# Ordering and placement of the unread TensorE transposes into `o_bank`, with the matching `UNREAD` slot table

A Trainium2 kernel in raw Bass, reviewed for correctness before it was run.

## The reference

~~~python
import numpy as np
import jax
import jax.numpy as jnp
def _softmax(x, axis=-1):
    return jax.nn.softmax(x, axis=axis)
def _gelu(x):
    return jax.nn.gelu(x, approximate=True)
def _silu(x):
    return jax.nn.silu(x)
def _sigmoid(x):
    return jax.nn.sigmoid(x)
def _layernorm(x, axis=-1, eps=1e-05):
    m = jnp.mean(x, axis=axis, keepdims=True)
    v = jnp.var(x, axis=axis, keepdims=True)
    return (x - m) / jnp.sqrt(v + eps)
def _scatter_add(tgt, idx, src, axis=0):
    return tgt.at[idx].add(src)
def _segment_sum(src, seg, n):
    return jax.ops.segment_sum(src, seg, n)
kernel_name = 'mk_xattn_ffn_d1_seqx_r4_8b3185'
def setup_inputs(seed: int=0):
    np.random.seed(seed)
    _w = jnp.asarray
    def _rec_inputs():
        import jax
        import jax.numpy as jnp
        _rk = jax.random.key(seed)
        x = 7.22e-05 + 1 * jax.random.normal(jax.random.fold_in(_rk, 1), (4, 512, 512), jnp.float32)
        _lenS = 512 - jax.random.randint(jax.random.fold_in(_rk, 7), (4,), 0, max(1, 512 // 4) + 1, jnp.int32)
        _lenS2 = 512 - jax.random.randint(jax.random.fold_in(_rk, 8), (4,), 0, max(1, 512 // 4) + 1, jnp.int32)
        _ctx_512P = jax.random.normal(jax.random.fold_in(_rk, 11), (4, 16, 128), jnp.float32)
        _ctx_512c = jax.random.dirichlet(jax.random.fold_in(_rk, 511), 0.3 * jnp.ones((16,), jnp.float32), (4, 512))
        _ctx_512t = jnp.einsum('bsk,bkd->bsd', _ctx_512c, _ctx_512P)
        _ctx_512t = _ctx_512t * jax.lax.rsqrt(jnp.mean(jnp.square(_ctx_512t)) + 1e-12) * 0.953939
        ctx_512 = -0.000514642 + 1.00011 * (_ctx_512t + 0.3 * jax.random.normal(jax.random.fold_in(_rk, 611), (4, 512, 128), jnp.float32))
        return (x, ctx_512)
    x, ctx_512 = _rec_inputs()
    def _L0_xattn_setup():
        import jax, jax.numpy as jnp
        import numpy as np
        N_HEADS = 16
        N_KV_HEADS = 4
        ROPE_THETA = 10000.0
        EPS = 1e-05
        def _rms_norm(x, w):
            var = jnp.mean(x * x, axis=-1, keepdims=True)
            return x * jax.lax.rsqrt(var + EPS) * w
        def _rope_sin_cos(T, head_dim, dtype):
            inv_freq = 1.0 / ROPE_THETA ** (jnp.arange(0, head_dim, 2, dtype=jnp.float32) / head_dim)
            t = jnp.arange(T, dtype=jnp.float32)
            freqs = jnp.outer(t, inv_freq)
            emb = jnp.concatenate([freqs, freqs], -1)
            return (jnp.sin(emb).astype(dtype)[None, None], jnp.cos(emb).astype(dtype)[None, None])
        def _rotate_half(x):
            h = x.shape[-1] // 2
            x1, x2 = (x[..., :h], x[..., h:])
            return jnp.concatenate([-x2, x1], axis=-1)
        key = jax.random.key(seed)
        ks = jax.random.split(key, 6)
        B, T, C = (2, 512, 512)
        Ckv = C // N_HEADS * N_KV_HEADS
        return {'q': jax.random.normal(ks[0], (B, T, C), jnp.float32), 'k': jax.random.normal(ks[1], (B, T, Ckv), jnp.float32), 'v': jax.random.normal(ks[2], (B, T, Ckv), jnp.float32), 'q_norm_w': jnp.ones((C,), jnp.float32), 'k_norm_w': jnp.ones((Ckv,), jnp.float32), 'w_out': jax.random.normal(ks[3], (C, C), jnp.float32) * C ** (-0.5)}
    _L0_xattn_all = _L0_xattn_setup()
    _L0_xattn_in = {k: v for k, v in _L0_xattn_all.items() if k in ('q_norm_w', 'k_norm_w', 'w_out')}
    del _L0_xattn_all
    def _L0_ffn_setup():
        import jax, jax.numpy as jnp
        import numpy as np
        H = 512
        I = 256
        K = 8
        E = 128
        TOPK = 4
        EPS = 1e-08
        key = jax.random.key(seed)
        ks = jax.random.split(key, 10)
        s = 0.02
        return {'x': jax.random.normal(ks[0], (4, 512, H), jnp.float32), 'w_router': jax.random.normal(ks[1], (H, E), jnp.float32) * s, 'w_gate': jax.random.normal(ks[2], (H, K * I), jnp.float32) * s, 'w_up': jax.random.normal(ks[3], (H, K * I), jnp.float32) * s, 'w_down': jax.random.normal(ks[4], (I, H), jnp.float32) * s, 'amplitudes': jax.random.normal(ks[5], (E, K, 2), jnp.float32) * 0.1, 'expert_scale': jnp.ones((E,), jnp.float32), 'shared_w_gate': jax.random.normal(ks[6], (H, 2 * I), jnp.float32) * s, 'shared_w_up': jax.random.normal(ks[7], (H, 2 * I), jnp.float32) * s, 'shared_w_down': jax.random.normal(ks[8], (2 * I, H), jnp.float32) * s}
    _L0_ffn_all = _L0_ffn_setup()
    _L0_ffn_in = {k: v for k, v in _L0_ffn_all.items() if k in ('w_router', 'w_gate', 'w_up', 'w_down', 'amplitudes', 'expert_scale', 'shared_w_gate', 'shared_w_up', 'shared_w_down')}
    del _L0_ffn_all
    return {'x': x, 'ctx_512': ctx_512, 'L0_xattn_q_norm_w': _L0_xattn_in['q_norm_w'], 'L0_xattn_k_norm_w': _L0_xattn_in['k_norm_w'], 'L0_xattn_w_out': _L0_xattn_in['w_out'], 'L0_ffn_w_router': _L0_ffn_in['w_router'], 'L0_ffn_w_gate': _L0_ffn_in['w_gate'], 'L0_ffn_w_up': _L0_ffn_in['w_up'], 'L0_ffn_w_down': _L0_ffn_in['w_down'], 'L0_ffn_amplitudes': _L0_ffn_in['amplitudes'], 'L0_ffn_expert_scale': _L0_ffn_in['expert_scale'], 'L0_ffn_shared_w_gate': _L0_ffn_in['shared_w_gate'], 'L0_ffn_shared_w_up': _L0_ffn_in['shared_w_up'], 'L0_ffn_shared_w_down': _L0_ffn_in['shared_w_down']}
def reference(x, ctx_512, L0_xattn_q_norm_w, L0_xattn_k_norm_w, L0_xattn_w_out, L0_ffn_w_router, L0_ffn_w_gate, L0_ffn_w_up, L0_ffn_w_down, L0_ffn_amplitudes, L0_ffn_expert_scale, L0_ffn_shared_w_gate, L0_ffn_shared_w_up, L0_ffn_shared_w_down):
    import jax
    import jax.numpy as jnp
    def _L0_xattn_ref(q, k, v, q_norm_w, k_norm_w, w_out):
        import jax, jax.numpy as jnp
        import numpy as np
        N_HEADS = 16
        N_KV_HEADS = 4
        ROPE_THETA = 10000.0
        EPS = 1e-05
        def _rms_norm(x, w):
            var = jnp.mean(x * x, axis=-1, keepdims=True)
            return x * jax.lax.rsqrt(var + EPS) * w
        def _rope_sin_cos(T, head_dim, dtype):
            inv_freq = 1.0 / ROPE_THETA ** (jnp.arange(0, head_dim, 2, dtype=jnp.float32) / head_dim)
            t = jnp.arange(T, dtype=jnp.float32)
            freqs = jnp.outer(t, inv_freq)
            emb = jnp.concatenate([freqs, freqs], -1)
            return (jnp.sin(emb).astype(dtype)[None, None], jnp.cos(emb).astype(dtype)[None, None])
        def _rotate_half(x):
            h = x.shape[-1] // 2
            x1, x2 = (x[..., :h], x[..., h:])
            return jnp.concatenate([-x2, x1], axis=-1)
        B, T, C = q.shape
        hd = C // N_HEADS
        g = N_HEADS // N_KV_HEADS
        q = _rms_norm(q, q_norm_w)
        k = _rms_norm(k, k_norm_w)
        q = q.reshape(B, T, N_HEADS, hd).transpose(0, 2, 1, 3)
        k = k.reshape(B, T, N_KV_HEADS, hd).transpose(0, 2, 1, 3)
        v = v.reshape(B, T, N_KV_HEADS, hd).transpose(0, 2, 1, 3)
        sin, cos = _rope_sin_cos(T, hd, q.dtype)
        q = q * cos + _rotate_half(q) * sin
        k = k * cos + _rotate_half(k) * sin
        qg = q.reshape(B, N_KV_HEADS, g, T, hd)
        scale = 1.0 / jnp.sqrt(jnp.asarray(hd, q.dtype))
        scores = jnp.einsum('bgnqd,bgkd->bgnqk', qg, k) * scale
        causal = jnp.tril(jnp.ones((T, T), bool))
        scores = jnp.where(causal, scores, jnp.asarray(-1e+30, scores.dtype))
        attn = jax.nn.softmax(scores, axis=-1)
        out = jnp.einsum('bgnqk,bgkd->bgnqd', attn, v)
        out = out.reshape(B, N_HEADS, T, hd).transpose(0, 2, 1, 3).reshape(B, T, C)
        return out @ w_out.T
    def _L0_ffn_ref(x, w_router, w_gate, w_up, w_down, amplitudes, expert_scale, shared_w_gate, shared_w_up, shared_w_down):
        import jax, jax.numpy as jnp
        import numpy as np
        H = 512
        I = 256
        K = 8
        E = 128
        TOPK = 4
        EPS = 1e-08
        B, S, _ = x.shape
        T = B * S
        xt = x.reshape(T, H)
        probs = jax.nn.softmax(xt @ w_router, axis=-1)
        topk_p, topk_idx = jax.lax.top_k(probs, TOPK)
        topk_w = topk_p / (jnp.sum(topk_p, axis=-1, keepdims=True) + EPS)
        gate = (xt @ w_gate).reshape(T, K, I)
        up = (xt @ w_up).reshape(T, K, I)
        basis = jax.nn.silu(gate) * up
        p = amplitudes[..., 0] ** 2 + amplitudes[..., 1] ** 2
        mix = p / (jnp.sum(p, axis=-1, keepdims=True) + EPS)
        mix_sel = mix[topk_idx]
        mixed = jnp.einsum('tek,tki->tei', mix_sel, basis)
        down = jnp.einsum('tei,ih->teh', mixed, w_down)
        coeff = topk_w * expert_scale[topk_idx]
        out = jnp.einsum('teh,te->th', down, coeff)
        shared = jax.nn.silu(xt @ shared_w_gate) * (xt @ shared_w_up) @ shared_w_down
        out = out + shared
        return out.reshape(B, S, H)
    x = x + _L0_xattn_ref(_layernorm(x, axis=-1), ctx_512, ctx_512, L0_xattn_q_norm_w, L0_xattn_k_norm_w, L0_xattn_w_out)
    x = x + _L0_ffn_ref(_layernorm(x, axis=-1), L0_ffn_w_router, L0_ffn_w_gate, L0_ffn_w_up, L0_ffn_w_down, L0_ffn_amplitudes, L0_ffn_expert_scale, L0_ffn_shared_w_gate, L0_ffn_shared_w_up, L0_ffn_shared_w_down)
    return x
_drawn_inputs = setup_inputs
def setup_inputs(seed=0):
    import zlib
    import numpy as np
    out = dict(_drawn_inputs(seed))
    spreads = {'L0_xattn_q_norm_w': (1.0, 0.2),
     'L0_xattn_k_norm_w': (1.0, 0.2),
     'L0_ffn_expert_scale': (1.0, 0.6)}
    factors = {'L0_ffn_w_router': 8.0,
     'L0_ffn_w_gate': 4.757,
     'L0_ffn_w_up': 4.648,
     'L0_ffn_w_down': 4.638,
     'L0_ffn_amplitudes': 8.0,
     'L0_ffn_shared_w_gate': 3.042,
     'L0_ffn_shared_w_up': 2.96,
     'L0_ffn_shared_w_down': 2.981}
    for name, (base, spread) in spreads.items():
        noise = np.random.default_rng([zlib.crc32(name.encode()), seed]).standard_normal(out[name].shape)
        drawn = base * np.exp(spread * noise) if base else spread * noise
        out[name] = jnp.asarray(drawn.astype(out[name].dtype))
    for name, factor in factors.items():
        out[name] = (out[name] * factor).astype(out[name].dtype)
    return out
~~~

## The kernel before

This version failed with a data race:

~~~text
PsumBankConflict: PSUM bank conflict (core 0): DVE READ(o_bank) and the earlier PE WRITE(o_bank) both use PSUM bank 5, partitions 0-31, and nothing orders them: the earlier instruction is PE instruction #250 and engine DVE is only synchronized with PE instructions through #237. Two engines may not access one 2048-byte PSUM bank within the same 32-partition quadrant at the same time, reads included and whether or not their bytes overlap (here partitions 0-127 on PE and 0-127 on DVE): the bank is one single-ported RAM per partition and the hardware does not arbitrate. On trn2 the NEFF runs to completion and NRT reports TRAINIUM_NC_ERROR_TYPE_PSUM_COLLISION (NRT_EXEC_COMPLETED_WITH_ERR, code 1004), a colliding read can return corrupted data and a colliding Activation or DVE write is mostly dropped; measured for every pairing of a PE write, an Activation read or write and a DVE read or write in one block, clean across quadrants and across banks. Order the two with a semaphore wait, or put them on different banks. (neuron-cc's scheduler fences such pairs, in a pass concourse does not run; Tile serializes the accesses to each PSUM bank.)
Prior Instruction I-9817 :  PE Matmult out=[dt.float32@o_bank_set:[[512, 128], [1, 128]]] in=[dt.float32@ident_set:[[128, 128], [1, 128]], dt.float32@ident_set:[[128, 128], [1, 128]]] start_tensor_calc=True stop_tensor_calc=True is_transpose=True tile_size=(128, 128) tile_position=(0, 0) 
[cut]
~~~

Parts that the change does not touch are left out, as marked.

~~~python
import math
from contextlib import ExitStack
import concourse.bass as bass
from concourse import mybir
SPAN = ((7, 6), (4, 8), (4, 8), (4, 9))
FIRST, LAST = -40, 248
CORE = dict(split=-1, inverse=0, maxima=0, spread=1, second_pass=3, inverse_turn=5,
            values=(6, 8), high=1)
LEAD = dict(inverse=-1, spread=1, second_pass=4, inverse_turn=5, values=(9, None), high=0)
FIRST_TILES = dict(
    rope=(-34, -32, -20, -12, -7, 6, 8, 14, 19, 24), turn=(-17, -13, -8, -1, 6, 12, 15, 21, 29, 31),
    stack=((), (), (), (), (7, 7, 7, 13), (17, 29), (16, 18, 18, 19), (22,) * 4, (30,) * 4, (35,) * 4))
SECOND_TILES = dict(
    rope=(-21, -17, -13, -9, -5, -2, 0, 7, 12, 17), turn=(-16, -12, -6, -5, -1, 4, 8, 12, 17, 21),
    stack=((-14, -8), (-11, -11, -10, -9), (-5, -4, -3, -2), (1, 1, 2, 3), (5, 5, 6, 6),
           (7, 8), (9, 10, 11, 12), (13, 14, 15, 16), (18, 19, 20, 21), (24, 25, 26, 27)))
LATER_TILES = dict(
    rope=(-26, -19, -15, -12, -8, -5, -1, 7, 12, 17), turn=(-21, -15, -12, -9, -3, 4, 8, 12, 17, 21),
    stack=((-20, -16), (-14, -13, -12, -11), (-8, -7, -6, -5), (0, 1, 2, 3), (5, 5, 6, 6),
           (7, 8), (9, 10, 11, 12), (13, 14, 15, 16), (18, 19, 20, 21), (24, 25, 26, 27)))
THROUGH_DRAM = (5,)
OWN_PLACE = 6
ROPE_DVE = (0, 1, 2)
APART = 3
STACKED_IN_PAIR = (1,)
PREP = dict(key_squares=(-39, 4, -29, -10), key_scale=(-36, 5, -26, -7), query_scale=(-35, 7, -23, -6))
SPLIT, LAST_SPLIT = dict(high=(3, 2), low=(2, 1)), dict(high=(5, 4), low=(4, 3))
MOMENTS = (-39, -38, 4, 5, -33, -27, -13, -9)
CONTEXT, STORED = -46, 0
ROPE3 = (-33, -32, -15, -9)
START = (32, 56, 80, 104, 128, 152, 176, 200, 222)
UNREAD_FIRST = 26, 5, 4, 7
UNREAD_AFTER_TURN = {-17: (5, 4, 5), -13: (6, 5, 5, 4)}
UNREAD = {-5: dict(scores=12), 1: dict(scores=13), 5: dict(probabilities=10), 12: dict(probabilities=9),
          15: dict(scores=2, turn=5), 19: dict(inverse=3, scores=4, probabilities=4), 21: dict(scores=8),
          22: dict(scores=5), 24: dict(scores=2), 26: dict(probabilities=8), 28: dict(maxima=8), 32: dict(scores=6),
          36: dict(scores=5, turn=4), 38: dict(route=4, probabilities=4), 39: dict(route=6), 40: dict(maxima=7)}
ROUTER_SPLIT, DOWN_SPLIT = (33, 35), 62
HIGH_DVE, EARLIER_LOW, LATER_RESIDUAL = {1: 36}, {1: (3, 2)}, START[0] + 2
LOADS, XLOAD, SELECT = (-7, 2, -3), 8, 1
PROJECT, LATE, SHARED, DOWN, UNITS = 0, ((2, 6), (4, 7), (6, 9)), 8, 10, 12
TILE_AT = dict(scales=(1, 3), normalize=(2, 4), turn_x=(3, 5), route=(6, 7))
PAIR_AT = dict(choose=8, keep=9, coefficients=9, turn_choice=10, mix=12)
BEFORE_AT = dict(turn_down=(8, 9))
def filler_slots():
    table = {}
    for p, start in enumerate(START):
        for i in range(2):
            if p < len(START) - 1:
                table[start + PROJECT + i] = "project", "wo", 2 * p + i
                table[start + SHARED + i] = "unit", 8, 2 * p + i
                for w in range(6):
                    table[start + UNITS + 2 * w + i] = "unit", w, 2 * p + i
            if p:
                for at, w in LATE:
                    table[start + at + i] = "unit", w, 2 * p - 2 + i
                table[start + DOWN + i] = "down", "ws", 2 * p - 2 + i
    return table
def attention_and_mixture_kernel(nc, x, ctx_in, q_norm_w, k_norm_w, w_out, w_router, w_units, w_down,
                                 shared_w_down, amplitudes, expert_scale, rope, out):
    F32, F32R, BF16 = mybir.dt.float32, mybir.dt.float32r, mybir.dt.bfloat16
    ALU, ACT, AX = mybir.AluOpType, mybir.ActivationFunctionType, mybir.AxisListType
    P = 128
    B, T, C = x.shape
    KVW = ctx_in.shape[2]
    D = rope.shape[3]
    HALF = D // 2
    KV = KVW // D
    G = C // D // KV
    TT = T // P
    NT = B * TT
    KC = C // P
    NC = B * KV
    NH = NC * G
    NE = w_router.shape[2]
    NW = w_units.shape[0]
    I = w_units.shape[3] // 2
    NK = amplitudes.shape[1]
    NS = NW - NK
    KD, KS = w_down.shape[1], shared_w_down.shape[1]
    ND = KD + KS
    DW = ND // 2 * P
    PARTS = (0, 1), (2, 3)
    TOPK = 4
    EPS = 1e-5
    EPS_FFN = 1e-8
    SCALE = 1.0 / math.sqrt(D)
    FAR = 1e30
    MAXROW = 3 * D
    ROWS = MAXROW + 2
    H = 2
    TH = TT // H
    Q = T // H
    NU = NC * H
    QR, KR, SR, AR, PR, XR, WR = 3, 6, 3, 4, 4, 3, 3
    NB = KV + 1
    W8, W9 = NK, NK + 1
    U0 = 3
    POOL_LOW = (3,)
    f32 = lambda ap: ap.bitcast(F32)
    heads = lambda ap: ap.rearrange("p t (h d) -> p t h d", d=D)
    def xt(g):
        return g % (XR * TT)
    common = ExitStack()
    with common:
        def sb(name, shape, dt=F32):
            return common.enter_context(nc.sbuf_tensor(name, shape, dt))
        x1 = sb("x1", [P, XR * TT, C])
        ct = sb("ct", [P, 2, TT, KVW])
        rope_t = sb("rope_t", [P, 2, TT, D])
        csq = sb("csq", [P, 2, 2, 2, TH, D])
        rw_b, r2_b = sb("rw_b", [P, TH, P]), sb("r2_b", [P, TH, P])
# ... lines 113 to 118 left out
        q_st, k_st = sb("q_st", [ROWS, QR, G, Q], F32R), sb("k_st", [ROWS, KR, T], F32R)
        pr, scores = sb("pr", [P, PR, G * Q]), sb("scores", [P, AR, T])
        mx, sums, rinv = (sb(n, [P, 2, TH, G]) for n in ("mx", "sums", "rinv"))
        mhl, m_t = sb("mhl", [P, 2, TH, 2 * G], F32R), sb("m_t", [2 * G, Q], F32R)
        rrep, r_t = sb("rrep", [P, TH, P]), sb("r_t", [P, 2, Q])
        o_h = sb("o_h", [P, KV, T], F32R)
        mask_qk = sb("mask_qk", [P, T])
        ident = sb("ident", [P, P])
        w_h, wd_h = sb("w_h", [P, WR, KC, 2 * I], F32R), sb("wd_h", [P, KD, C], F32R)
        t_h, t_l = sb("t_h", [P, KC, T], F32R), sb("t_l", [P, KC, T], F32R)
        xn = sb("xn", [P, C])
        with ExitStack() as before:
            early = before.enter_context(nc.sbuf_tensor("early", [P, 2, G, TH * (TH + 1) // 2 * P], F32))
        macc, hs8, hs9 = sb("macc", [P, TT, I]), sb("hs8", [P, 2, I]), sb("hs9", [P, 2, I])
        th, gb = sb("th", [P, 2, I]), sb("gb", [P, 2, I])
        with ExitStack() as before:
            r3 = before.enter_context(nc.sbuf_tensor("r3", [P, 2, TH * G, 3, D], F32))
            rw_v, r2_v = (before.enter_context(nc.sbuf_tensor(n, [P, TH, P], F32)) for n in ("rw_v", "r2_v"))
# ... lines 137 to 145 left out
        def in_place(names, dt):
            with ExitStack() as stack:
                shapes = [P, WR, KC, 2 * I], [P, KD, C], [P, KC, 2 * NE], [P, KV, T]
                return [stack.enter_context(nc.sbuf_tensor(n, shape, dt)) for n, shape in zip(names, shapes)]
        w_l, wd_l, rt_w, o_l = in_place(("w_l", "wd_l", "rt_w", "o_l"), F32R)
        w_raw, wd_raw, rt_raw, att = in_place(("w_raw", "wd_raw", "rt_raw", "att"), F32)
        def bank(name, banks=1):
            return common.enter_context(nc.psum_tensor(name, [P, 512 * banks], F32))
        pair = bank("pair", 2)
        s_bank = [bank(f"s{i}") for i in range(SR)]
        o_bank = bank("o_bank")
        u_bank = [bank("u0"), bank("u1")]
        turned_copy = nc.dram_tensor("turned_copy", [H * NB, 2, D, G, Q], F32).ap()
        def sem(name):
            return common.enter_context(nc.semaphore(name))
# ... lines 161 to 188 left out
        s_pb, s_ex, s_sel, s_pv = (sem(n) for n in ("pass_b", "exp", "exp_masked", "value_product"))
        s_att, s_oh, s_ol = sem("attended"), sem("out_high"), sem("out_low")
        s_proj, s_x1 = sem("projected"), sem("residual")
        s_ampq, s_mixs = sem("amp_step"), sem("mix_table")
# ... lines 193 to 237 left out
        def maxima_in(s, first):
            u = of_later_span(s, "maxima")
            return u if u is not None and (u < H * KV) == first else None
        def of_span(s, name):
# ... lines 242 to 308 left out
        def splits(s, name):
            def ahead_of(i):
                if name == "low" and i in EARLIER_LOW:
                    return EARLIER_LOW[i]
                return (SPLIT if i < len(chunks) - 1 else LAST_SPLIT)[name]
            return [(i, k) for i, at in enumerate(chunk_slot) for ks, ahead in zip(((0, 1), (2, 3)), ahead_of(i))
                    if s == at - ahead for k in ks]
# ... lines 316 to 404 left out
        def weights_split(i, k):
            if k in POOL_LOW:
                return s_wlp, i * len(POOL_LOW) + sum(j in POOL_LOW for j in range(k + 1))
            return s_wl, i * (KC - len(POOL_LOW)) + sum(j not in POOL_LOW for j in range(k + 1))
        def high_made(i, k):
            if i in HIGH_DVE:
# ... lines 411 to 428 left out
        def short_products(s):
            found = []
            if (u := of_span(s, "inverse_turn")) is not None:
                found.append(("inverse", u))
            if (g := mixture(s, "route")) is not None:
                found.append(("route", g))
            found += [("scores", u * G * TH + m) for u, m in first_pass_tiles(s)[:1] if not apart(u * G * TH + m)]
            if (u := maxima_in(s, first=True)) is not None:
                found.append(("maxima", u - KV))
            for n in tiles_in(s, "turn"):
                if n > U0:
                    found.append(("turn", n))
            found += [("scores", u * G * TH + m) for u, m in first_pass_tiles(s)[1:] if not apart(u * G * TH + m)]
            if (u := maxima_in(s, first=False)) is not None:
                found.append(("maxima", u - KV))
            if (p := routing(s, "turn_choice")) is not None:
                found.append(("choice", p))
# ... lines 446 to 453 left out
        short_no = {f: i for i, f in enumerate(shorts)}
        short_read = dict(maxima=s_mout, turn=s_tl, inverse=s_rout, scores=s_max, x=s_txl, route=s_lg,
                          choice=s_cfo, mix=s_wt, down=s_dl)
        def short(kind, i):
# ... lines 458 to 468 left out
        def scores_bank(i):
            return u_bank[i // APART % 2] if apart(i) else short("scores", i)
        def scores_free(i):
            if not apart(i):
                return short_free("scores", i)
            return (s_max, i - 2 * APART + 1) if apart(i - 2 * APART) else stacks_read[False]
        def masked_scores(u, m):
            h, j, t, i = span(u)[1], m // TH, m % TH, u * G * TH + m
            if u < KV:
                return early[:, u % 2, j, t * (t + 1) // 2 * P:(t + 1) * (t + 2) // 2 * P]
            return scores[:, i % AR, 0:(h * TH + t + 1) * P]
        def load_chunk(e, i):
            p, w = chunks[i]
# ... lines 482 to 487 left out
        def sync_engine(e):
# ... lines 489 to 556 left out
            for s in slots:
                for n in tiles_in(s - STORED, "turn"):
                    if through_dram(n):
                        store_turned(n)
                for i in range(WR, len(chunks)):
                    if s == chunk_slot[i - WR] + 2:
                        load_chunk(e, i)
# ... lines 564 to 576 left out
                if s == LOADS[2]:
                    first_weights()
                if (u := of_later_span(s, "maxima")) is not None:
                    rows(u)
                if s - 1 in fillers and fillers[s - 1][0] == "down":
# ... lines 582 to 591 left out
        def pool_engine(e):
            e.memset(half_neg[:], -0.5).then_inc(s_small, 1)
            e.memset(ident[:], 0.0)
            e.memset(lg[:, :, :, NE:NE + 8], -1.0)
            e.memset(top4[:], -1.0).then_inc(s_sent, 1)
            e.memset(mask_qk[:], 0.0).then_inc(s_zero, 1)
            e.wait_ge(s_zero, 1)
            e.affine_select(out=ident[:], in_=ident[:], compare_op=ALU.not_equal, fill=1.0, base=0,
                            pattern=[[-1, P]], channel_multiplier=1)
            tri = mask_qk[:, T - P:T]
# ... lines 602 to 753 left out
        def scalar_engine(e):
# ... lines 755 to 763 left out
            def turned_high(n):
                e.wait_ge(s_turn, n + 1)
                for m in [m for m in range(U0 + 1, n) if m % 2 == n % 2 and OWN_PLACE not in (m, n)][-1:]:
                    for s, v in turned_read(m):
                        e.wait_ge(s, v)
                e.activation(turned(n)[0], short("turn", n)[:, 0:Q], ACT.Copy).then_inc(s_th, 1)
            def stacked_high(n):
                for i, (turned, done) in enumerate(((s_turn_a, s_th_a), (s_turn, s_th))):
# ... lines 772 to 774 left out
            def maxima_out(u):
                e.wait_ge(s_mt, u - KV + 1)
                if u > KV:
                    e.wait_ge(*max_rows(u - 1))
                e.activation(m_t[:], short("maxima", u - KV)[0:2 * G, 0:Q], ACT.Copy).then_inc(s_mout, 1)
            def row_sum(u, m):
                h, j, t, i = span(u)[1], m // TH, m % TH, u * G * TH + m
# ... lines 782 to 787 left out
            def inverse_out(u):
                e.wait_ge(s_rt1, u + 1)
                if u >= 2:
                    e.wait_ge(s_att, u - 1)
                e.activation(r_t[:, u % 2, :], short("inverse", u)[:, 0:Q], ACT.Copy).then_inc(s_rout, 1)
            def exponential(u, k):
# ... lines 794 to 802 left out
            def out_high(u):
                b, h, kv = span(u)
                e.wait_ge(s_att, u + 1)
                e.activation(o_h[:, kv, h * Q:(h + 1) * Q], att[:, kv, h * Q:(h + 1) * Q], ACT.Copy).then_inc(s_oh, 1)
            def normalize(n):
# ... lines 808 to 821 left out
            def logits_low(g):
                e.wait_ge(s_route, g + 1)
                if g >= 4:
                    e.wait_ge(s_prob, g // 2 - 1)
                e.activation(ex[:, g // 2 % 2, g % 2, :], short("route", g)[:, NE:2 * NE], ACT.Copy).then_inc(s_lgl, 1)
            def router_exp(p):
                r = p % 2
# ... lines 829 to 851 left out
            e.wait_ge(s_mask, 1)
            e.activation(k_st[MAXROW:ROWS, :, :], ident[MAXROW:ROWS, 0:1].unsqueeze(2).broadcast_to([ROWS - MAXROW, KR, T]),
                         ACT.Identity, scale=0.0, bias=1.0).then_inc(s_ones, 1)
            def high(n):
# ... lines 856 to 859 left out
            for s in slots:
                if (u := maxima_in(s, first=True)) is not None:
                    maxima_out(u)
                for u in attended_before(s):
                    out_high(u)
                for n in tiles_in(s, "turn"):
                    high(n)
                if (u := of_span(s, "inverse_turn")) is not None:
                    inverse_out(u)
                if s - 1 in fillers and fillers[s - 1][0] == "unit":
                    tanh(fillers[s - 1])
                if (g := mixture(s, "route")) is not None:
                    logits_low(g)
                if (g := mixture(s, "normalize")) is not None:
# ... lines 874 to 899 left out
        def vector_engine(e):
# ... lines 901 to 985 left out
            def turned_low(n):
                e.wait_ge(s_th, n + 1)
                high, low = turned(n)
                e.tensor_tensor(low, short("turn", n)[:, 0:Q], f32(high), ALU.subtract
                                ).then_inc(s_tl, 1)
            def stacked_low(n):
# ... lines 992 to 1024 left out
            def attended(u):
# ... lines 1026 to 1029 left out
                if hb >= H:
                    e.wait_ge(s_proj, (hb - H + 1) * TH)
                e.tensor_tensor(att[:, kv, h * Q:(h + 1) * Q], o_bank[:, u % 2 * Q:(u % 2 + 1) * Q],
                                r_t[:, u % 2, :], ALU.mult).then_inc(s_att, 1)
            def residual(f):
                n = f[2]
# ... lines 1036 to 1075 left out
            def logits(g):
                p, r = g // 2, g // 2 % 2
                e.wait_ge(s_lgl, g + 1)
                if p >= 2 and g % 2 == 0:
                    e.wait_ge(s_coef, p - 1)
                e.tensor_tensor(lg[:, r, g % 2, 0:NE], short("route", g)[:, 0:NE], ex[:, r, g % 2, :], ALU.add).then_inc(s_lg, 1)
                if g % 2:
                    e.wait_ge(s_lg, g + 1)
# ... lines 1084 to 1155 left out
                e.wait_ge(s_ga, n + 1)
                e.scalar_tensor_tensor(to, th[:, n % 2, :], scale, gate_v, ALU.mult, ALU.mult).then_inc(s_gb, 1)
            def down_low(g, k):
                e.wait_ge(s_dh, 2 * g + k + 1)
                e.tensor_tensor(d_l[:, g % 2, k * DW:(k + 1) * DW], short("down", 2 * g + k)[:, 0:DW],
                                f32(d_h[:, g % 2, k * DW:(k + 1) * DW]), ALU.subtract).then_inc(s_dl, 1)
            def finish(f):
                g = f[2]
                xs = x1[:, xt(g), :]
                e.wait_ge(s_down, g + 1)
                e.tensor_tensor(xs, xs, u_bank[filler_no[f] % 2][:], ALU.add).then_inc(s_done, 1)
            def low(n):
                if n <= U0:
                    stacked_low(n)
                else:
                    turned_low(n)
            evict = dict(unit=gate, project=residual, down=finish)
            for s in slots:
                for u, m in first_pass_tiles(s)[:1]:
                    row_max(u, m)
                for n in tiles_in(s, "turn"):
                    low(n)
                for i, at in HIGH_DVE.items():
                    if s == at:
                        for k in range(KC):
                            weights_high(i, k)
                if s - 1 in fillers and s != LATER_RESIDUAL:
                    evict[fillers[s - 1][0]](fillers[s - 1])
                if s == DOWN_SPLIT:
                    for k in range(KD):
                        down_weights_low(k)
                if s == START[0]:
                    mixture_table()
                for u, m in first_pass_tiles(s)[1:]:
                    row_max(u, m)
                if s == LATER_RESIDUAL:
                    residual(fillers[s - 1])
                if (p := routing(s, "keep")) is not None:
                    keep_largest(p)
                if (p := routing(s, "choose")) is not None:
                    choose(p)
                if (hb := of_half(s, "key_squares")) is not None:
                    key_squares(hb)
                if (p := routing(s, "mix")) is not None:
                    token_weights(p)
                if (u := of_later_span(s, "split")) is not None:
                    maxima_split(u)
                for n in tiles_in(s, "rope"):
                    if rope_on_dve(n):
                        rope(n)
                for n in range(U0 + 1):
                    if s == ROPE3[n]:
                        rope_stacked(n)
                if s == ROUTER_SPLIT[1]:
                    router_low()
                if (g := mixture(s, "turn_x")) is not None:
                    x_low(g)
                if (g := mixture(s, "route")) is not None:
                    logits(g)
                if (g := turned_down(s)) is not None:
                    for k in range(2):
                        down_low(g, k)
                if (p := routing(s, "coefficients")) is not None:
                    coefficients(p)
                for u in value_block(s):
                    attended(u)
                for g in moments_in(s):
                    moments(g)
                if (u := of_span(s, "inverse")) is not None:
                    inverse(u)
                for i, k in splits(s, "low"):
                    if k not in POOL_LOW:
                        weights_low(i, k)
        def tensor_engine(e):
            p_free = [stacks_read[True]] if STACKED_IN_PAIR else [(s_mask, 1)]
            valued = []
            def unread(count):
                half = len(valued) % 2
                if len(valued) > 1:
                    e.wait_ge(s_att, len(valued) - 1)
                for _ in range(count):
                    e.transpose(o_bank[:, half * Q:half * Q + P], ident[:], ident[:])
            def unread_in(s, place):
                if count := UNREAD.get(s, {}).get(place, 0):
                    unread(count)
            def turn_in(n):
                e.wait_ge(*roped(n))
                e.wait_ge(s_mask, 1)
                e.wait_ge(*short_free("turn", n))
                bank = short("turn", n)
                for t in range(TH):
                    last = e.transpose(bank[:, t * P:(t + 1) * P], r1_b[:, n % 2, t, :], ident[:])
                last.then_inc(s_turn, 1)
            def turn_stacked(n):
                e.wait_ge(*roped(n))
                e.wait_ge(s_mask, 1)
                for i, done in enumerate((s_turn_a, s_turn)):
                    e.wait_ge(*stack_free(n, i))
                    for j in range(2):
                        for t in range(TH):
                            copies = r3[:, n % 2, t * G + 2 * i + j].rearrange("p c d -> p (c d)")
                            last = e.transpose(stack_banks(n)[i][0:MAXROW, j * Q + t * P:j * Q + (t + 1) * P], copies, ident[:])
                    last.then_inc(done, 1)
            def maxima_turn(u):
                e.wait_ge(s_mlo, u - KV + 1)
                e.wait_ge(*short_free("maxima", u - KV))
                bank = short("maxima", u - KV)
                for t in range(TH):
                    last = e.transpose(bank[0:2 * G, t * P:(t + 1) * P], f32(mhl[:, u % 2, t, :]), ident[:])
                last.then_inc(s_mt, 1)
            def inverse_turn(u):
                e.wait_ge(s_rrep, u + 1)
                e.wait_ge(*short_free("inverse", u))
                bank = short("inverse", u)
                for t in range(TH):
                    last = e.transpose(bank[:, t * P:(t + 1) * P], rrep[:, t, :], ident[:])
                last.then_inc(s_rt1, 1)
            def pass_a(u, m):
                b, h, kv = span(u)
                j, t, i = m // TH, m % TH, u * G * TH + m
                w = max((h * TH + t + 1) * P, 2 * P)
                for s, v in keys_in(u):
                    e.wait_ge(s, v)
                e.wait_ge(*queries_in(u, j))
                e.wait_ge(*scores_free(i))
                e.matmul(scores_bank(i)[:, 0:w], q_st[0:MAXROW, u % QR, j, t * P:(t + 1) * P],
                         k_st[0:MAXROW, (b * KV + kv) % KR, 0:w], start=True, stop=True).then_inc(s_pa, 1)
            def turn_probabilities(u, k):
                e.wait_ge(s_sum, (u + 1) * G * TH)
                e.wait_ge(*p_free[0])
                w = Q - seen(u, k)
                for j in range(G):
                    for t in range(k, TH):
                        at = j * w + t * P - seen(u, k)
                        last = e.transpose(pair[:, at:at + P], masked_scores(u, j * TH + t)[:, k * P:(k + 1) * P], ident[:])
                last.then_inc(s_pb, 1)
                p_free[0] = (s_ex, step_no(u, k) + 1)
            def pass_b(u, k):
                b, h, kv = span(u)
                e.wait_ge(*max_rows(u))
                e.wait_ge(s_ones, 1)
                e.wait_ge(*p_free[0])
                w = Q - seen(u, k)
                n = T // w
                for i in range(G // n):
                    dst = pair[:, i * T:(i + 1) * T].rearrange("p (j n) -> p j n", j=n)
                    last = e.matmul(dst, k_st[:, (b * KV + kv) % KR, k * P:(k + 1) * P],
                                    q_st[:, u % QR, i * n:(i + 1) * n, Q - w:Q], start=True, stop=True)
                last.then_inc(s_pb, 1)
                p_free[0] = (s_ex, step_no(u, k) + 1)
            def value_products(spans):
                for u in spans:
                    b, h, kv = span(u)
                    if u >= 2:
                        e.wait_ge(s_att, u - 1)
                    for k in range(steps(u)):
                        n, w = step_no(u, k), Q - seen(u, k)
                        end = (u % 2 + 1) * Q
                        e.wait_ge(*probable(u, k))
                        for j in range(G):
                            last = e.matmul(o_bank[j * D:(j + 1) * D, end - w:end], ct[:, b % 2, k, kv * D:(kv + 1) * D],
                                            pr[:, n % PR, j * w:(j + 1) * w], start=(k == 0), stop=(k == steps(u) - 1))
                last.then_inc(s_pv, sum(steps(u) for u in spans))
            def turn_x(n):
                e.wait_ge(s_xn, n + 1)
                e.wait_ge(*short_free("x", n))
                bank = short("x", n)
                for k in range(KC):
                    last = e.transpose(bank[:, k * P:(k + 1) * P], xn[:, k * P:(k + 1) * P], ident[:])
                last.then_inc(s_xt, 1)
            def route(n):
                cols = slice(n % TT * P, (n % TT + 1) * P)
                e.wait_ge(s_txl, n + 1)
                e.wait_ge(s_rtl, 1)
                e.wait_ge(*short_free("route", n))
                bank = short("route", n)
                for k in range(KC):
                    for m, t in enumerate((t_h, t_l)):
# ... lines 1334 to 1336 left out
            def turn_choice(p):
# ... lines 1338 to 1340 left out
                for t in range(2):
                    last = e.transpose(bank[:, t * P:(t + 1) * P], cf[:, t, 0:NE], ident[:])
                last.then_inc(s_cft, 1)
            def mix(p):
# ... lines 1345 to 1351 left out
            def turn_down(g):
# ... lines 1353 to 1358 left out
                for h in range(2):
                    e.wait_ge(*short_free("down", 2 * g + h))
                    bank = short("down", 2 * g + h)
                    for k in range(ND // 2):
                        last = e.transpose(bank[:, k * P:(k + 1) * P], blocks[h * (ND // 2) + k], ident[:])
                    last.then_inc(s_dt, 1)
            def project(f, part):
# ... lines 1366 to 1394 left out
                if part == 1:
                    last.then_inc(s_unit, 1)
            def down(f, part):
                g = f[2]
                i, n = chunk_no[g // 2, "ws"], filler_no[f]
                if part == 0:
                    e.wait_ge(s_dl, 2 * g + 2)
                    e.wait_ge(s_wdl, KD)
                    e.wait_ge(*evicted(order[n - 2]))
                for k in range(part * ND // 2, (part + 1) * ND // 2):
                    if k < KD:
                        wh, wl = wd_h[:, k, :], wd_l[:, k, :]
                    else:
                        if g % 2 == 0:
                            e.wait_ge(*weights_split(i, k - KD))
                        wh, wl = w_h[:, i % WR, k - KD, :], w_l[:, i % WR, k - KD, :]
                    rows = slice(k * P, (k + 1) * P)
                    for m, (dd, ww) in enumerate(((d_h, wh), (d_h, wl), (d_l, wh))):
                        last = e.matmul(u_bank[n % 2][:], dd[:, g % 2, rows], ww, start=(k == 0 and m == 0),
                                        stop=(k == ND - 1 and m == 2))
                if part == 1:
                    last.then_inc(s_down, 1)
            def turn(n):
                if n <= U0:
                    turn_stacked(n)
                else:
                    turn_in(n)
            def probabilities(u, k):
                if u < KV:
                    turn_probabilities(u, k)
                else:
                    pass_b(u, k)
            product = dict(unit=unit, project=project, down=down)
            e.wait_ge(s_mask, 1)
            unread(UNREAD_FIRST[0])
            e.wait_ge(s_agg, TH)
            unread(UNREAD_FIRST[1])
            e.wait_ge(s_ktab_v, 1)
            unread(UNREAD_FIRST[2])
            e.wait_ge(s_rs_v, 1)
            unread(UNREAD_FIRST[3])
            for s in slots:
                unread_in(s, "inverse")
                if (u := of_span(s, "inverse_turn")) is not None:
                    inverse_turn(u)
                unread_in(s, "route")
                if (g := mixture(s, "route")) is not None:
                    route(g)
                unread_in(s, "scores")
                for u, m in first_pass_tiles(s)[:1]:
                    pass_a(u, m)
                unread_in(s, "maxima")
                if (u := maxima_in(s, first=True)) is not None:
                    maxima_turn(u)
                unread_in(s, "turn")
                for n in tiles_in(s, "turn"):
                    turn(n)
                if s == FIRST_TILES["turn"][0]:
                    unread(UNREAD_AFTER_TURN[s][0])
                    e.wait_ge(s_rc_v, 2)
                    unread(UNREAD_AFTER_TURN[s][1])
                    e.wait_ge(s_rs_v, 2)
                    unread(UNREAD_AFTER_TURN[s][2])
                if s == FIRST_TILES["turn"][1]:
                    unread(UNREAD_AFTER_TURN[s][0])
                    e.wait_ge(s_rs_v, 3)
                    unread(UNREAD_AFTER_TURN[s][1])
                    e.wait_ge(s_tl_a, 1)
                    unread(UNREAD_AFTER_TURN[s][2])
                    e.wait_ge(s_tl, 1)
                    unread(UNREAD_AFTER_TURN[s][3])
                if s in fillers:
                    product[fillers[s][0]](fillers[s], 0)
                if (spans := value_block(s)):
                    value_products(spans)
                    valued.extend(spans)
                for u, m in first_pass_tiles(s)[1:]:
                    pass_a(u, m)
                if (u := maxima_in(s, first=False)) is not None:
                    maxima_turn(u)
                if (p := routing(s, "turn_choice")) is not None:
                    turn_choice(p)
                if (g := mixture(s, "turn_x")) is not None:
                    turn_x(g)
                if (p := routing(s, "mix")) is not None:
                    mix(p)
                unread_in(s, "probabilities")
                if (step := second_pass_step(s)) is not None:
                    probabilities(*step)
                if (g := turned_down(s)) is not None:
                    turn_down(g)
                if s in fillers:
                    product[fillers[s][0]](fillers[s], 1)
        with nc.Block() as block:
            @block.sync
            def _(e):
                sync_engine(e)
            @block.gpsimd
            def _(e):
                pool_engine(e)
            @block.scalar
            def _(e):
                scalar_engine(e)
            @block.vector
            def _(e):
                vector_engine(e)
            @block.tensor
            def _(e):
                tensor_engine(e)
def _rope_tables(length, width):
    import numpy as np
    exponent = np.arange(0, width, 2, dtype=np.float32) / np.float32(width)
    inv_freq = (np.float32(1.0) / np.power(np.float32(10000.0), exponent)).astype(np.float32)
    freqs = np.outer(np.arange(length, dtype=np.float32), inv_freq).astype(np.float32)
    cos, sin = np.cos(freqs), np.sin(freqs)
    return np.stack([np.concatenate([cos, cos], -1), np.concatenate([-sin, sin], -1)]).astype(np.float32)
def _layout(inputs):
    import numpy as np
    def rows(a):
        return a.reshape(-1, 128, a.shape[1]).transpose(1, 0, 2)
    take = lambda name: np.asarray(inputs[name])
    amplitudes = take("L0_ffn_amplitudes")
    k = amplitudes.shape[1]
    gate, up = take("L0_ffn_w_gate"), take("L0_ffn_w_up")
    width = gate.shape[1] // k
    gate = np.concatenate([gate, take("L0_ffn_shared_w_gate")], 1)
    up = np.concatenate([up, take("L0_ffn_shared_w_up")], 1)
    units = np.stack([rows(np.concatenate([gate[:, w:w + width], up[:, w:w + width]], 1))
                      for w in range(0, gate.shape[1], width)])
    rope = _rope_tables(512, 32).reshape(2, -1, 128, 32).transpose(2, 0, 1, 3)
    named = [("x", take("x")), ("ctx", take("ctx_512")), ("q_norm_w", take("L0_xattn_q_norm_w")),
             ("k_norm_w", take("L0_xattn_k_norm_w")), ("w_out_t", rows(take("L0_xattn_w_out").T)),
             ("w_router", rows(take("L0_ffn_w_router"))), ("w_units", units),
             ("w_down", rows(take("L0_ffn_w_down"))), ("shared_w_down", rows(take("L0_ffn_shared_w_down"))),
             ("amplitudes", amplitudes), ("expert_scale", take("L0_ffn_expert_scale")),
             ("rope", rope)]
    return [(name, np.ascontiguousarray(a)) for name, a in named]
def kernel(**inputs):
    import concourse.bacc as bacc
    from concourse.bass_utils import run_bass_kernel_spmd
    nc = bacc.Bacc("TRN2", target_bir_lowering=False, num_devices=1, dynamic_dma_scratch_size=1024)
    arrays, args = {}, []
    for name, a in _layout(inputs):
        arrays[f"in_{name}"] = a
        args.append(nc.dram_tensor(f"in_{name}", a.shape, mybir.dt.from_np(a.dtype),
                                   kind="ExternalInput").ap())
    shape = arrays["in_x"].shape
    args.append(nc.dram_tensor("out", shape, mybir.dt.float32, kind="ExternalOutput").ap())
    attention_and_mixture_kernel(nc, *args)
    r = run_bass_kernel_spmd(nc, [arrays], core_ids=[0])
    return r.results[0]["out"]
~~~

## The change

The kernel fills TensorE's idle gaps with transposes of `ident` whose results nobody reads, so that the array stays busy while real operands are still being made. They are written into `o_bank`, the PSUM bank of the attention value products. This version holds each such group until VectorE has evacuated every span whose value product has been issued, and always writes columns `0:P`. One group, in slot 38 before `route`, is dropped from the table.

~~~diff
--- before.py
+++ after.py
@@ -33,9 +33,9 @@
 UNREAD_AFTER_TURN = {-17: (5, 4, 5), -13: (6, 5, 5, 4)}
 UNREAD = {-5: dict(scores=12), 1: dict(scores=13), 5: dict(probabilities=10), 12: dict(probabilities=9),
           15: dict(scores=2, turn=5), 19: dict(inverse=3, scores=4, probabilities=4), 21: dict(scores=8),
           22: dict(scores=5), 24: dict(scores=2), 26: dict(probabilities=8), 28: dict(maxima=8), 32: dict(scores=6),
-          36: dict(scores=5, turn=4), 38: dict(route=4, probabilities=4), 39: dict(route=6), 40: dict(maxima=7)}
+          36: dict(scores=5, turn=4), 38: dict(probabilities=4), 39: dict(route=6), 40: dict(maxima=7)}
 ROUTER_SPLIT, DOWN_SPLIT = (33, 35), 62
 HIGH_DVE, EARLIER_LOW, LATER_RESIDUAL = {1: 36}, {1: (3, 2)}, START[0] + 2
 LOADS, XLOAD, SELECT = (-7, 2, -3), 8, 1
 PROJECT, LATE, SHARED, DOWN, UNITS = 0, ((2, 6), (4, 7), (6, 9)), 8, 10, 12
@@ -1227,15 +1227,14 @@
                     if k not in POOL_LOW:
                         weights_low(i, k)
         def tensor_engine(e):
             p_free = [stacks_read[True]] if STACKED_IN_PAIR else [(s_mask, 1)]
-            valued = []
+            value_spans_begun = [0]
             def unread(count):
-                half = len(valued) % 2
-                if len(valued) > 1:
-                    e.wait_ge(s_att, len(valued) - 1)
+                if value_spans_begun[0]:
+                    e.wait_ge(s_att, value_spans_begun[0])
                 for _ in range(count):
-                    e.transpose(o_bank[:, half * Q:half * Q + P], ident[:], ident[:])
+                    e.transpose(o_bank[:, 0:P], ident[:], ident[:])
             def unread_in(s, place):
                 if count := UNREAD.get(s, {}).get(place, 0):
                     unread(count)
             def turn_in(n):
@@ -1466,9 +1465,9 @@
                 if s in fillers:
                     product[fillers[s][0]](fillers[s], 0)
                 if (spans := value_block(s)):
                     value_products(spans)
-                    valued.extend(spans)
+                    value_spans_begun[0] = spans[-1] + 1
                 for u, m in first_pass_tiles(s)[1:]:
                     pass_a(u, m)
                 if (u := maxima_in(s, first=False)) is not None:
                     maxima_turn(u)
~~~

## The check

The check is the build for the chip, then a run in the instruction-level simulator with its race detector on. The run must end, and the outputs must be finite and agree with the reference within bounds. The ways it can end:

A. it passes
B. a data race: two accesses to the same memory (SBUF, PSUM or DRAM) that nothing orders, a PSUM bank conflict among them
C. a semaphore race: a wait that different increments can meet, or an increment or clear that is not ordered with a wait and can change what the wait sees
D. deadlock or hang: instructions wait on each other for ever, whether the build finds the cycle, the simulator stops, or the run times out
E. NaN or inf turns up in an output or on the way
F. wrong values: finite, but they differ from the reference by more than the check allows
G. a read of memory that was never written or still holds another tile's data, or an access out of bounds
H. the build refuses the kernel: no space, an operand or instruction that the hardware rules do not allow, or a check of the builder such as low-precision accumulation
I. the chip stops the program with an error

## The review, before the run

**`o_bank`: unread writes against VectorE reads (the earlier fault).** The only reader shown is `attended(u)`, which ends in `.then_inc(s_att, 1)`. The old code waited for `len(valued) - 1` and wrote the other half, so the newest span could still be read from the same bank and quadrants. Using the other columns did not help: the Trainium skill's PSUM page says collisions go by bank and 32-partition quadrant, whatever the columns.

`value_spans_begun[0] = spans[-1] + 1` followed by `e.wait_ge(s_att, value_spans_begun[0])` now demands every issued span. After spans 0 and 1 the wait is 2, where it used to be 1. Before any value product there is no wait, and no read of the bank can be pending.

**Next read after an unread write.** `attended` of a later span follows that span's `s_pv` increment. `value_products` attaches it to its last matmul, which comes after the unread transposes in TensorE's program order. The old report fits this: VectorE was synchronized through #237, the unread write was #250, and the read belonged to the span already finished. No such read can remain outstanding now.

**Lost data and accumulation bits.** Columns `0:P` belong to the even half. The wait means that half is already in `att`. No unread group sits inside `value_products`, so no accumulation is cut. Each span's `k == 0` matmuls use `start=True` in each 32-partition block, so bits left by the transposes do not matter.

**Deadlock.** The stricter wait needs `attended` of the newest span. That needs `s_pv`, already issued by TensorE, the inverse through `inverse_out`, and VectorE's earlier program. The schedule helpers are cut. Reading `SPAN` as lengths of 7 for the first four spans and 6 for the next four, and `values` as offsets by half, value blocks fall at 9, 16, 23, 30 and 36.
- The inverse turns fall at 5, 12, 19, 26 and 33, each before its value block.
- Slot 12 and 15 groups need `s_att` 1; slots 19 to 22 need 2; slots 24 to 28 need 3; slots 32 and 36 need 4; slots 38 to 40 need 5.
- The tightest is slot 24 after a block at 23. VectorE's slot 23 needs TensorE work of slot 23 or earlier, so no cycle forms.
- Should a block share a slot with a `probabilities` group, `turn_down` and the second half of a filler follow the group among slot work VectorE could need. `turn_down` begins after `START[1]`, well past slot 40, and filler eviction is one slot late.
- The extra `s_proj` wait in `attended` starts at `hb >= H`, which is span 8, after the last unread group.

**Value products against the previous span's read.** `value_products` waits only for `s_att >= u - 1`, so span u-1 may look unprotected. In the early slots the new unread waits cover it. Later, four or more slots lie between blocks, and `pass_a`, where it stands between them, likely waits through `scores_free` on `s_max` from row maxima that VectorE runs after that `attended`. This path is unchanged, but it deserves the least trust because the helpers are not visible.

**Semaphores.** The shown `s_att` increment comes from one engine, by one, in span order; a `>=` wait has one meaning. `spans` is already iterated twice, so it is a sequence, and `spans[-1]` is valid if it ascends, as `attended` assumes.

**Shapes, initialization, build.** `o_bank[:, 0:P]` is 128×128 fp32 inside one bank, the same transpose form as before. `ident` is covered by `e.wait_ge(s_mask, 1)` before the first group. No allocation changes.

**Numerics.** No real operand or result changes; dropping the slot 38 group removes only unread work.

Chances: A 84%, B 7%, C 1%, D 4%, E 0.5%, F 2%, G 0.5%, H 0.5%, I 0.5%.

Forecast: A.

## The result

The version passed the check. It also gave the right result on a Trainium2 chip.

## Why

**What the two runs show.** The earlier version stopped on a PSUM bank conflict. A VectorE read of `o_bank` was not ordered against an earlier TensorE write whose operands were both `ident`, so the write was an `unread` transpose. The new version passed. Its only differences are the wait in `unread`, the columns that `unread` writes, and one group dropped from `UNREAD`.

**Unread writes after a read.** The reader shown is `attended(u)`, which reads `o_bank` and ends in `.then_inc(s_att, 1)`. The old `unread` waited for `len(valued) - 1`, and only `if len(valued) > 1`. With one span issued it waited for nothing, and with two it waited for one, so this wait never covered the newest span's read.

Writing the other half's columns gave no protection. The report names partitions 0-127 on both sides and says a conflict does not depend on overlapping bytes. The new code sets `value_spans_begun[0] = spans[-1] + 1` and waits `e.wait_ge(s_att, value_spans_begun[0])`. After span u the wait is u + 1, which is met only when span u itself has been read.

**Reads after unread writes.** The next span's read must follow that span's `last.then_inc(s_pv, ...)`. That increment sits on a matmul that TensorE issues after the unread group. The wait lines of `attended` are left out, and the clean run supports this order.

**Lost results.** Writing always to `o_bank[:, 0:P]` is safe because the wait covers every issued span. With the old wait, the fixed columns could have overwritten an even span not yet read (not run). The first value matmul in each quadrant has `start=(k == 0)`, so bits that the transposes set add nothing to a result.

**No cycle from the stricter wait.** In a TensorE slot, the groups named `inverse`, `route`, `scores`, `maxima` and `turn` come before `value_products(spans)`, and `probabilities` comes after it. The counter is raised only after `value_products` has issued its matmuls. The waiter is therefore always later in TensorE's order than the `s_pv` increment that `attended` needs. That alone does not exclude a cycle: the inverse and VectorE's earlier program must not need TensorE work behind the group either. The review argued this by slots, and the run ended.

Raising the counter before the products, with a group between the two, would have been a deadlock (not run). TensorE would wait on `s_att` for a span whose `s_pv` increment stood later in its own stream.

**The off-by-one.** `spans[-1]` without `+ 1` would wait for u instead of u + 1. For single-span blocks that is the old count again, and the old run failed with it.

**Value products against the previous span's read.** As for `s_att`, `value_products` itself waits only for at least u - 1. By the review's slot counts, an unread group that waits for span u - 1 stands between the early blocks. Later blocks must be ordered through other waits. The run found no conflict, but the helpers that would show the path are left out.

**What is not settled.** No run separates the three edits, so whether the slot 38 `route` group would have passed is not known. The earlier report does not say which span was being read.

## On a chip

The chip run also gave the right result, and the semaphore order does not depend on how fast each engine runs. The Trainium skill's PSUM page says a kernel inherits the written-bits the previous one left, and by the code `start=(k == 0)` makes that harmless for the value products. Nothing shown says whether the unread transposes save any time.

## The review in hindsight

The forecast was right. The step that decided it was reading the wait as a count of finished spans: the new code "now demands every issued span. After spans 0 and 1 the wait is 2, where it used to be 1." The review then closed the other direction with `s_pv` and showed that the fixed columns `0:P` rest on the same wait.

One small gap is that it did not mention the old case with a single issued span, where `if len(valued) > 1` meant no wait at all. The forecast does not change, but it is the plainest form of the earlier fault.

The slot numbers in the deadlock part were inferred from `SPAN` and `values`, and the review said the helpers were cut. The pass agrees with them but does not confirm each one.

## What to carry to other kernels

When an engine writes throwaway results into a PSUM bank that another engine reads, order it against every read of that bank and its quadrants, both those still outstanding and those that come after the write. Choosing other columns is no protection. Turn the wait into a count: if u + 1 reads have been made possible, waiting for u leaves the newest one open. When a wait is made stricter, check that whatever the awaited increment needs from the waiter's engine, the other engine's earlier program included, is issued earlier in the waiter's own stream.
